# A change to a kernel

A Trainium2 kernel in raw Bass. Each change is traced through the code before it is run; then its result is given, and at the end why.

## The inputs

From the reference program:

~~~python
kernel_name = 'mk_seq_postln_d1_jaxref_r4_b46bf4'
~~~

The reference program's inputs, by name, type and shape:

~~~text
L0_attn_x: float32 [2, 2048, 256]
L0_attn_w_qkv: float32 [768, 256]
L0_attn_w_o: float32 [256, 256]
L0_attn_ln1_g: float32 [256]
L0_attn_ln1_b: float32 [256]
L0_attn_ln2_g: float32 [256]
L0_attn_ln2_b: float32 [256]
L0_attn_mlp_w1: float32 [1024, 256]
L0_attn_mlp_b1: float32 [1024]
L0_attn_mlp_w2: float32 [256, 1024]
L0_attn_mlp_b2: float32 [256]
L0_ffn_wqkv: float32 [2, 256, 1536]
L0_ffn_q_scale: float32 [2, 64]
L0_ffn_k_scale: float32 [2, 64]
L0_ffn_wo: float32 [2, 512, 256]
L0_ffn_ln_g: float32 [2, 256]
L0_ffn_ln_b: float32 [2, 256]
L0_ffn_w1: float32 [2, 256, 1364]
L0_ffn_b1: float32 [2, 1364]
L0_ffn_w2: float32 [2, 682, 256]
L0_ffn_b2: float32 [2, 256]
~~~

## The kernel

This version passes the check below. Parts that the changes do not touch are left out, as marked.

~~~python
from contextlib import ExitStack
import concourse.bass as bass
import numpy as np
from concourse import mybir
F32 = mybir.dt.float32
F32R = mybir.dt.float32r
ALU = mybir.AluOpType
ACT = mybir.ActivationFunctionType
AX = mybir.AxisListType
P = 128
B, SEQ, D = 2, 2048, 256
TOK = B * SEQ
NCH = TOK // P
U = 4
ITERS = NCH // U
KD = D // P
GT = 4 * P
NGRP = TOK // GT
LAYERS = 2
EPS = 1e-5
RING = 4
SPLIT = 8
MASKED = -1.0e30
BIG = 3.0e38
# ... lines 25 to 38 left out
    def head(self, p, i):
        row, tiles = p % self.HPT, 2 * (p // self.HPT)
        return (tiles + i) * self.HPT + row
ATT_A = Attention(heads=16, dim=16, rows=48, row_step=64, ahead=1)
ATT_B = Attention(heads=8, dim=64, rows=64, row_step=64, ahead=2)
class Mlp:
    def __init__(self, hidden, tile, gated):
        self.H, self.FT, self.gated = hidden, tile, gated
        self.NF = -(-hidden // tile)
        self.rows = [min(tile, hidden - tile * f) for f in range(self.NF)]
        self.IN = hidden * (2 if gated else 1)
        self.WCOLS = KD * self.IN + self.NF * D
MLP_A = Mlp(4 * D, P, False)
MLP_B = Mlp(int(D * 4 * 2 / 3), 114, True)
WA = max(ATT_A.WCOLS, ATT_B.WCOLS)
WM = max(MLP_A.WCOLS, MLP_B.WCOLS)
def build(nc, io):
    x_state = nc.dram_tensor("x_state", ((LAYERS + 1) * TOK, D), F32, kind="Internal").ap()
    x_state_sh = nc.dram_tensor("x_state_sh", ((LAYERS + 1) * (TOK + P), P), F32, kind="Internal").ap()
    x_mid = nc.dram_tensor("x_mid", (TOK, D), F32, kind="Internal").ap()
    x_mid_sh = nc.dram_tensor("x_mid_sh", (TOK + P, P), F32, kind="Internal").ap()
    ctx = ExitStack()
    with ctx:
        def sbuf(name, shape, dt=F32, at=ctx):
            return at.enter_context(nc.sbuf_tensor(name, shape, dt))
        def sem(name):
            return ctx.enter_context(nc.semaphore(name))
        bank = [ctx.enter_context(nc.psum_tensor(f"bank{i}", [P, 512], F32)) for i in range(8)]
# ... lines 67 to 137 left out
        hid = [sbuf(f"hid{i}", [P, GT], at=m_ctx) for i in range(RING)]
# ... lines 139 to 150 left out
        def sems(prefix, names):
            return {n: sem(f"{prefix}_{n}") for n in names.split()}
# ... lines 153 to 158 left out
        SA = sems("a", " ".join(n for n in att_names.split() if n not in
                                "k_proj q_squared k_squared norm2_part norm2_ready rnorm_ready rope_ready q_parts k_parts q_rot k_rot".split()))
        SB = sems("b", " ".join(n for n in att_names.split() if n not in
# ... lines 162 to 165 left out
        MA = sems("ma", " ".join(n for n in mlp_names.split() if n not in ("hid_ready", "u_lo_pool", "out_store")))
        MB = sems("mb", mlp_names)
        def next_mlp(c):
            return MLP_A if c is ATT_A else MLP_B
        def wait_apart(eng, *waits):
            values = [(s, v if isinstance(v, int) else eng.snap(v)) for s, v in waits]
            for _, v in values:
                if not isinstance(v, int):
                    eng.lower_val(v)
            eng.wait_ge(consts_set, 1)
            for s, v in values:
                eng.wait_ge(s, v)
# ... lines 178 to 191 left out
        def load_attention_weights(sp, which, splits):
            if splits is not None:
                sp.wait_ge(wm_split, splits * SPLIT)
            sp.dma_start(w_raw[:, 0:which.shape[-1]], which).then_inc(wa_loaded, 16)
        def load_mlp_weights(sp, which, splits):
            sp.wait_ge(wa_split, splits * SPLIT)
            sp.dma_start(w_raw[:, 0:which.shape[-1]], which).then_inc(wm_loaded, 16)
        def sp_attention(sp, c, S, layer):
            gated = c is ATT_B
            def load(n_local, slot):
                rows = bass.ds(n_local * P, P) if not isinstance(n_local, int) else slice(n_local * P, n_local * P + P)
                if c is ATT_A:
                    sp.dma_start(x_in[:, slot, 0:2, :].rearrange("p a d -> p (a d)"),
                                 io["x"][rows, :]).then_inc(S[f"load{slot}"], 16)
                    return
                srow = bass.ds(layer * TOK + n_local * P, P)
                hrow = bass.ds(layer * (TOK + P) + n_local * P, P)
                s = S[f"load{slot}"]
                sp.dma_start(x_in[:, slot, 0:3:2, :], x_state[srow, :].rearrange("p (a d) -> p a d", a=2)).then_inc(s, 16)
                sp.dma_start(x_in[:, slot, 1, :], x_state_sh[hrow, :]).then_inc(s, 16)
                sp.dma_start(rope_in[:, slot, :], io["rope"][rows, :]).then_inc(s, 16)
# ... lines 213 to 258 left out
        def sp_mlp(sp, c, S, layer, opening=False):
            def token_rows(ap, start, cols=slice(0, D)):
                r = bass.ds(start, GT) if not isinstance(start, int) else slice(start, start + GT)
                return ap[r, cols].rearrange("(c p) d -> p c d", p=P)
            def load_old(t_local, slot):
                sp.dma_start(g_old[slot][:], token_rows(io["x"] if c is MLP_A else x_state, t_local * GT)).then_inc(
                    S[f"old{slot}"], 16)
            def load(t_local, slot):
                s = S[f"load{slot}"]
                halves = [g_in[slot][:, :, i, :] for i in range(3)]
                if c is MLP_A:
                    sp.dma_start(g_in[slot][:, :, 0:2, :].rearrange("p c a d -> p c (a d)"),
                                 token_rows(x_mid, t_local * GT)).then_inc(s, 16)
                    return
                sp.dma_start(halves[0], token_rows(x_mid, t_local * GT, slice(0, P))).then_inc(s, 16)
                sp.dma_start(halves[1], token_rows(x_mid_sh, t_local * GT, slice(0, P))).then_inc(s, 16)
                sp.dma_start(halves[2], token_rows(x_mid, t_local * GT, slice(P, D))).then_inc(s, 16)
# ... lines 276 to 341 left out
        def product3(out, a_hi, a_lo, b_hi, b_lo, first, last):
            nc.tensor.matmul(out, a_hi, b_hi, start=first, stop=False)
            nc.tensor.matmul(out, a_hi, b_lo, start=False, stop=False)
            return nc.tensor.matmul(out, a_lo, b_hi, start=False, stop=last)
        def pe_attention(pe, c, S, layer):
# ... lines 347 to 369 left out
            def transpose_x(m, slot):
                if c is ATT_A:
                    pe.wait_ge(S["z_ready"], m + 1)
                    src = z[:, :]
                else:
                    pe.wait_ge(S[f"load{slot}"], load_count(c, m, slot))
                    src = x_in[:, slot, 0:2, :].rearrange("p a d -> p (a d)")
                for k in range(KD):
                    mm = nc.tensor.transpose(work[1][:, k * P:k * P + P], src[:, k * P:k * P + P], ident[:])
                mm.then_inc(S["xt_ready"], 1)
            def transpose_tiles(bank_, source, tile0, done):
                for i in range(4):
                    mm = nc.tensor.transpose(bank_[:, i * P:i * P + P], source[:, (tile0 + i) * P:(tile0 + i + 1) * P],
                                             ident[:])
                mm.then_inc(done, 1)
            def transpose_stack(n, part):
                if part == 0:
                    pe.wait_ge(S["qk_lo"], 2 * n + 2)
                elif part == 1:
                    pe.wait_ge(S["v_copied"], n + 1)
                else:
                    pe.wait_ge(S["kt_copied"], n * 2 + (part - 1))
                src = (k_stack if part < 2 else q_stack)[:].rearrange("p h s d -> p (h s d)").bitcast(F32)
                transpose_tiles(work[1 + part % 2], src, 4 * (part % 2), S["kt_ready" if part < 2 else "qt_ready"])
            def transpose_qk(n, projected):
                for i, (rotated, squared, done) in enumerate((("q_rot", "q_squared", "qt_ready"),
                                                              ("k_rot", "k_squared", "kt_ready"))):
                    if projected is not None:
                        pe.wait_ge(S[squared], projected + 1)
                    pe.wait_ge(S[rotated], n + 1)
                    transpose_tiles(work[1 + i], rot[i], 0, S[done])
# ... lines 401 to 414 left out
            def transpose_probs(g, p):
                pe.wait_ge(S["probs_ready"], g * c.NP + (p + 1))
                for i in range(4):
                    mm = nc.tensor.transpose(probs_t[p % 2][:, i * P:i * P + P], probs[p % 2][:, i * P:i * P + P],
                                             ident[:])
                mm.then_inc(S["pt_ready"], 1)
            def value_pair(g, e, p):
                by, k, per = evacuator(c, p)
                pe.wait_ge(S[by], g * per + (k + 1))
                for hh in range(2):
                    h = c.head(p, hh)
                    cols = slice(h * c.DH, h * c.DH + c.DH)
                    for blk, slot in ((0, (e - 1) % U), (1, e)):
                        i = 2 * hh + blk
                        mm = nc.tensor.matmul(heads_out[:, cols], pt[p % 2][:, i * P:i * P + P], v_tok[slot][:, cols],
                                              start=(blk == 0), stop=(blk == 1))
                mm.then_inc(S["pv_done"], 1)
            def output(g, more):
                pe.wait_ge(S["o_ready"], g + 1)
                if more[2] and c is ATT_B:
                    pe.wait_ge(S["v_copied"], g + 3)
                for k in range(c.KO):
                    mm = nc.tensor.transpose(work[0][:, k * P:k * P + P], o_tok[:, k * P:k * P + P], ident[:])
                mm.then_inc(S["ot_ready"], 1)
            def out_project(g):
                pe.wait_ge(S["o_hi"], g + 1)
                pe.wait_ge(S["o_lo"], g + 1)
                for k in range(c.KO):
                    mm = product3(work[0][:, 0:D], o_hi[:, k * P:k * P + P], o_lo[:, k * P:k * P + P],
                                  wo_hi[:, k, :], wo_lo[:, k, :], k == 0, k == c.KO - 1)
                mm.then_inc(S["wo_ready"], 1)
# ... lines 446 to 463 left out
            def step_a(g, e, j, g_local, more):
                for p in range(c.NP):
# ... lines 466 to 470 left out
                    if more[1]:
                        if p < 2:
                            project(g + 1, p)
                        elif p < 6:
                            transpose_stack(g + 1, p - 2)
                    if p == 0:
# ... lines 477 to 479 left out
                    else:
                        if p == 1 and more[-1]:
                            pe.wait_ge(S["o_ready"], g)
                        value_pair(g, e, p - 1)
                    if p == 2 and more[-1]:
                        output(g - 1, more)
                    if p == 4 and more[-1]:
                        out_project(g - 1)
                    if p == 6 and more[2]:
                        transpose_x(g + 2, (e + 2) % U)
                if not more[1]:
# ... lines 491 to 494 left out
            def step(g, e, j, g_local, more):
                n = g + c.AHEAD
                for p in range(c.NP):
                    transpose_probs(g, p)
                    if p + 2 < c.NP:
                        score_pair(g, e, p + 2)
                    if more[2] and p < 3:
                        project(n, p)
                    if p == 0:
# ... lines 504 to 510 left out
                    score_pair(g + 1, (e + 1) % U, 0)
                output(g, more)
                if more[1]:
                    score_pair(g + 1, (e + 1) % U, 1)
                if more[c.AHEAD + 1]:
                    transpose_x(n + 1, (e + c.AHEAD + 1) % U)
                if not more[1]:
                    pe_mlp(pe, next_mlp(c), MB, layer, opening=True)
                out_project(g)
            attention_loop(pe, c, layer, prologue, step_a if c is ATT_A else step)
            pe.wait_ge(S["y_ready"], NCH if layer is None else layer * NCH + NCH)
        def load_count(c, n, slot):
            per = 16 if c is ATT_A else 48
            return (n - slot) * (per // U) + per
        def evacuator(c, p):
            if c is ATT_A:
                return ("pt_dve", p // 2, 4) if p % 2 == 0 else ("pt_act", p // 2, 4)
            return ("pt_dve", 0, 1) if p == 0 else ("pt_act", p - 1, 3)
        def pe_mlp(pe, c, S, layer, opening=False):
            w1_hi = wm_hi[:, 0:KD * c.IN].rearrange("p (k n) -> p k n", k=KD)
            w1_lo = wm_lo[:, 0:KD * c.IN].rearrange("p (k n) -> p k n", k=KD)
            w2_hi = wm_hi[:, KD * c.IN:c.WCOLS].rearrange("p (k n) -> p k n", k=c.NF)
            w2_lo = wm_lo[:, KD * c.IN:c.WCOLS].rearrange("p (k n) -> p k n", k=c.NF)
            h_banks, xt_banks = bank[0:4], bank[4:6]
            y_banks = [bank[6:8], bank[2:4]]
            def transpose_z(t):
                pe.wait_ge(S["z_ready"], t + 1)
                for k in range(KD):
                    for i in range(4):
                        mm = nc.tensor.transpose(xt_banks[k][:, i * P:i * P + P], g_z[:, i, k * P:k * P + P], ident[:])
                mm.then_inc(S["xt_ready"], 1)
            def hidden(t, f, steady):
                r = c.rows[f]
                if c.gated:
                    if f >= 2:
                        pe.wait_ge(S["hid_ready"], t * c.NF + (f - 1))
                    elif f == 1 and steady:
                        pe.wait_ge(S["y_added"], t * 4)
                    targets = [(h_banks[(2 * f) % 4], c.H + f * c.FT), (h_banks[(2 * f + 1) % 4], f * c.FT)]
                else:
                    if f >= 4:
                        pe.wait_ge(S["gate_ready"], t * c.NF + (f - 3))
                    elif f == 2 and steady:
                        pe.wait_ge(S["y_added"], t * 4)
                    targets = [(h_banks[f % 4], f * c.FT)]
                for out, c0 in targets:
                    for k in range(KD):
                        mm = product3(out[0:r, :], w1_hi[:, k, c0:c0 + r], w1_lo[:, k, c0:c0 + r],
                                      g_h_hi[:, k, :], g_h_lo[:, k, :], k == 0, k == KD - 1)
                    mm.then_inc(S["in_ready"], 1)
            def down(t, half):
                for f in range(c.NF):
                    r = c.rows[f]
                    if half == 0:
                        pe.wait_ge(S["u_hi"], t * c.NF + (f + 1))
                        if c.gated:
                            pe.wait_ge(S[["u_lo_dve", "u_lo_pool"][f % 2]], t * 3 + (f // 2 + 1))
                        else:
                            pe.wait_ge(S["u_lo_dve"], t * c.NF + (f + 1))
                    for i in range(2):
                        ch = 2 * half + i
                        mm = product3(y_banks[half][i][:, 0:D], u_hi[0:r, f, ch * P:ch * P + P], u_lo[0:r, f, ch * P:ch * P + P],
                                      w2_hi[0:r, f, :], w2_lo[0:r, f, :], f == 0, f == c.NF - 1)
                mm.then_inc(S["y_ready"], 1)
            def group(t, more, steady=True):
                pe.wait_ge(S["h_hi"], t + 1)
                pe.wait_ge(S["h_lo"], t + 1)
                for f in range(c.NF):
                    hidden(t, f, steady)
                if more:
                    transpose_z(t + 1)
                down(t, 0)
                down(t, 1)
# ... lines 584 to 593 left out
        def _(pe):
            pe.wait_ge(consts_loaded, 16)
            pe_attention(pe, ATT_A, SA, None)
            pe_mlp(pe, MLP_A, MA, None)
            with pe.Fori(0, LAYERS) as layer:
                pe_attention(pe, ATT_B, SB, layer)
                pe_mlp(pe, MLP_B, MB, layer)
        def piece(cols, i):
            w = -(-cols // SPLIT)
            return slice(i * w, min(cols, i * w + w))
        def pieces_of_step(c, j, e):
            if not isinstance(j, int) or j < ITERS - 1:
                return []
            n = 4 if c is ATT_A else 3
            return list(range(n * e, min(SPLIT, n * e + n)))
        def split_low(eng, engine, lo, hi, hi_done, done, cols, i, before):
            eng.wait_ge(hi_done, before * SPLIT + (i + 1))
            at = piece(cols, i)
            engine.tensor_tensor(lo[:, at], w_raw[:, at], hi[:, at].bitcast(F32), ALU.subtract).then_inc(done, 1)
        def dve_attention(v, c, S, layer):
# ... lines 614 to 616 left out
            def heads(ap, n=None):
                return ap.rearrange("p (h d) -> p h d", d=c.DH)
            def layer_norm_stats(m, slot):
                v.wait_ge(S[f"load{slot}"], load_count(c, m, slot))
                nc.vector.bn_stats(stats[:], x_in[:, slot, 0:2, :].rearrange("p a d -> p (a d)")).then_inc(S["ln_stats"], 1)
                wait_apart(v, (S["ln_stats"], m + 1))
                nc.vector.bn_aggr(mean_var[:], stats[:]).then_inc(S["ln_aggr"], 1)
                v.wait_ge(S["ln_aggr"], m + 1)
                nc.vector.tensor_scalar_add(var_eps[:], mean_var[:, 1:2], EPS).then_inc(S["ln_var"], 1)
            def normalize(m, slot):
                v.wait_ge(S["ln_rstd"], m + 1)
                nc.vector.tensor_scalar(z[:], x_in[:, slot, 0:2, :].rearrange("p a d -> p (a d)"), mean_var[:, 0:1], rstd[:], ALU.subtract,
                                        ALU.mult).then_inc(S["z_ready"], 1)
            def h_transposed(m):
                v.wait_ge(S["xt_ready"], m + 1)
                if c is ATT_A:
                    for k in range(KD):
                        ins = nc.vector.tensor_scalar(h32[:, k * P:k * P + P], work[1][:, k * P:k * P + P],
                                                      vec_a[:, k:k + 1], vec_a[:, 2 + k:3 + k], ALU.mult, ALU.add)
                    ins.then_inc(S["h32_ready"], 1)
                else:
                    v.wait_ge(S["h_hi"], m + 1)
                    nc.vector.tensor_tensor(h_lo[:], work[1][:, 0:D], h_hi[:].bitcast(F32),
                                            ALU.subtract).then_inc(S["h_lo"], 1)
            def split_qk_low(n):
                v.wait_ge(S["qk_hi"], 2 * n + 2)
                q_src = work[1][:, 0:256].rearrange("p (h d) -> p h d", d=c.DH)
                k_src = work[1][:, 256:512].rearrange("p (h d) -> p h d", d=c.DH)
                nc.vector.scalar_tensor_tensor(q_stack[:, :, 2, :], q_src, c.DH ** -0.5, q_stack[:, :, 0, :].bitcast(F32),
                                               ALU.mult, ALU.subtract).then_inc(S["qk_lo"], 1)
                nc.vector.tensor_tensor(k_stack[:, :, 1, :], k_src, k_stack[:, :, 0, :].bitcast(F32),
                                        ALU.subtract).then_inc(S["qk_lo"], 1)
            def norms(n, i):
                v.wait_ge(S[["q_squared", "k_squared"][i]], n + 1)
                nc.vector.tensor_reduce(norm2[:, 8 * i:8 * i + 8], heads(squares[i][:]), AX.X,
                                        ALU.add).then_inc(S["norm2_part"], 1)
                if i == 1:
                    v.wait_ge(S["norm2_part"], 2 * n + 2)
                    nc.vector.tensor_scalar_max(norm2c[:], norm2[:], 1e-24).then_inc(S["norm2_ready"], 1)
            def rotate_q(n):
                v.wait_ge(S["rope_ready"], n + 1)
                v.wait_ge(S["q_squared"], n + 1)
                rotate(nc.vector, 0, S["q_parts"])
                v.wait_ge(S["q_parts"], 4 * n + 3)
                nc.vector.tensor_tensor(cos_part[0][:], cos_part[0][:], squares[0][:], ALU.add).then_inc(S["q_parts"], 1)
            def scale_rotated(n):
                for i, summed, done in ((0, "q_parts", "q_rot"), (1, "k_parts", "k_rot")):
                    v.wait_ge(S[summed], 4 * n + 4)
                    v.wait_ge(S["rnorm_ready"], n + 1)
                    r = rnorm[:, 8 * i:8 * i + 8].unsqueeze(2).to_broadcast([P, c.NH, c.DH])
                    nc.vector.tensor_tensor(heads(rot[i][:]), heads(cos_part[i][:]), r, ALU.mult).then_inc(S[done], 1)
            def copy_q_t(n, half=0):
                v.wait_ge(S["qt_ready"], n * c.TB + (half + 1))
                q_t = q_t_a if c is ATT_A else q_t_b
                nc.vector.tensor_copy(q_t[:, 4 * half:4 * half + 4, :].rearrange("p t q -> p (t q)"),
                                      work[1 + half][:]).then_inc(S["qt_copied"], 1)
            def mask_pair(g, e, p, it=None, first=False):
                waits = [(S["scores_ready"], g * c.NP + (p + 1))]
# ... lines 675 to 686 left out
            def copy_probs(g, p):
                by, k, per = evacuator(c, p)
                if by != "pt_dve":
                    return
                v.wait_ge(S["pt_ready"], g * c.NP + (p + 1))
                if p >= 2:
                    v.wait_ge(S["pv_done"], g * c.NP + (p - 1))
                nc.vector.tensor_copy(pt[p % 2][:], probs_t[p % 2][:]).then_inc(S["pt_dve"], 1)
            def normalize_heads(g, e):
                v.wait_ge(S["pv_done"], g * c.NP + c.NP)
                nc.vector.reciprocal(inv_sum[:, 0:c.NH], row_sum[:, e % 2, 0:c.NH]).then_inc(S["inv_ready"], 1)
                v.wait_ge(S["inv_ready"], g + 1)
                r = inv_sum[:, 0:c.NH].unsqueeze(2).to_broadcast([P, c.NH, c.DH])
                nc.vector.tensor_tensor(heads(o_tok[:, 0:c.OC]), heads(heads_out[:, 0:c.OC]), r,
                                        ALU.mult).then_inc(S["o_ready"], 1)
            def split_o(g):
                v.wait_ge(S["ot_ready"], g + 1)
                v.wait_ge(S["o_hi"], g + 1)
                nc.vector.tensor_tensor(o_lo[:, 0:c.OC], work[0][:, 0:c.OC], o_hi[:, 0:c.OC].bitcast(F32),
                                        ALU.subtract).then_inc(S["o_lo"], 1)
            def add_residual(g, e):
                v.wait_ge(S["wo_ready"], g + 1)
                per = 16 if c is ATT_A else 32
                v.wait_ge(S[f"store{e % 2}"], (g - e % 2) * (per // 2) + per)
                res = x_in[:, e, 0:2, :] if c is ATT_A else x_in[:, e, 0:3:2, :]
                nc.vector.tensor_tensor(y_out[:, e % 2, :].rearrange("p (a d) -> p a d", a=2),
                                        work[0][:, 0:D].rearrange("p (a d) -> p a d", a=2), res,
                                        ALU.add).then_inc(S["y_ready"], 1)
            def make_mask0(j):
                src = mask0_prev[:, j, :] if isinstance(j, int) else \
                    mask0_prev[:, bass.ds(j, 1), :].rearrange("p a k -> p (a k)")
                nc.vector.tensor_copy(mask0[:, 0:P], src).then_inc(S["mask0_ready"], 1)
            def prologue(base):
                v.wait_ge(S["params"], 64 if layer is None else layer * 64 + 64)
# ... lines 721 to 817 left out
        def rotate(engine, i, done):
            x = qk[i][:].rearrange("p (h d) -> p h d", d=64)
            half = 32
            def table(a, lo, hi):
                return rope[:, a, lo:hi].unsqueeze(1).to_broadcast([P, 8, hi - lo])
            engine.tensor_tensor(cos_part[i][:].rearrange("p (h d) -> p h d", d=64), x, table(2 * i, 0, 64),
                                 ALU.mult).then_inc(done, 1)
            s = squares[i][:].rearrange("p (h d) -> p h d", d=64)
            engine.tensor_tensor(s[:, :, 0:half], x[:, :, half:64], table(2 * i + 1, 0, half), ALU.mult).then_inc(done, 1)
            engine.tensor_tensor(s[:, :, half:64], x[:, :, 0:half], table(2 * i + 1, half, 64), ALU.mult).then_inc(done, 1)
        def m_load_count(c, t, slot):
            per = 16 if c is MLP_A else 48
            return (t - slot) * (per // 2) + per
        def dve_mlp(v, c, S, layer, opening=None):
            vec = vec_a if c is MLP_A else vec_b
            g0c = 4 if c is MLP_A else 0
            def ln_in(slot, i):
                return g_in[slot][:, i, 0:2, :].rearrange("p a d -> p (a d)")
            def norm_stats(t, slot):
                v.wait_ge(S[f"load{slot}"], m_load_count(c, t, slot))
                for i in range(4):
                    ins = nc.vector.bn_stats(g_stats[:, i, :], ln_in(slot, i))
                ins.then_inc(S["stats"], 1)
                wait_apart(v, (S["stats"], t + 1))
                for i in range(4):
                    ins = nc.vector.bn_aggr(g_mv[:, i, :], g_stats[:, i, :])
                ins.then_inc(S["aggr"], 1)
                v.wait_ge(S["aggr"], t + 1)
                nc.vector.tensor_scalar_add(g_ve[:], g_mv[:, :, 1], EPS).then_inc(S["var"], 1)
            def normalize(t, slot):
                v.wait_ge(S["rstd"], t + 1)
                for i in range(4):
                    ins = nc.vector.tensor_scalar(g_z[:, i, :], ln_in(slot, i), g_mv[:, i, 0:1],
                                                  g_rstd[:, i:i + 1], ALU.subtract, ALU.mult)
                ins.then_inc(S["z_ready"], 1)
            def gain_bias(t):
                v.wait_ge(S["xt_ready"], t + 1)
                for k in range(KD):
                    nc.vector.tensor_scalar(g_h32[:, k, :], bank[4 + k][:], vec[:, g0c + k:g0c + k + 1],
                                            vec[:, g0c + 2 + k:g0c + 3 + k], ALU.mult, ALU.add).then_inc(S["h32_ready"], 1)
            def value(t, f):
                r = c.rows[f]
                v.wait_ge(S["in_ready"], t * (2 * c.NF) + (2 * f + 2))
                v.wait_ge(S["gate_ready"], t * c.NF + (f + 1))
                if f >= RING:
                    v.wait_ge(S["u_hi"], t * c.NF + (f - RING + 1))
                    v.wait_ge(S[["u_lo_dve", "u_lo_pool"][f % 2]], t * 3 + ((f - RING) // 2 + 1))
                nc.vector.scalar_tensor_tensor(hid[f % RING][0:r, :], bank[(2 * f + 1) % 4][0:r, :], vec[0:r, 4 + f:5 + f],
                                               gate[f % RING][0:r, :], ALU.add, ALU.mult).then_inc(S["hid_ready"], 1)
            def low(t, f):
                r = c.rows[f]
                src = hid if c.gated else gate
                v.wait_ge(S["u_hi"], t * c.NF + (f + 1))
                if c.gated:
                    v.wait_ge(S["hid_ready"], t * c.NF + (f + 1))
                nc.vector.tensor_tensor(u_lo[0:r, f, :], src[f % RING][0:r, :], u_hi[0:r, f, :].bitcast(F32),
                                        ALU.subtract).then_inc(S["u_lo_dve"], 1)
            def second_product(t, slot):
                v.wait_ge(S["res_ready"], t + 1)
                if c is MLP_B:
                    v.wait_ge(S["store"], t * 32 + 32)
                for i in range(4):
                    if i % 2 == 0:
                        v.wait_ge(S["y_ready"], t * 2 + (i // 2 + 1))
                    y = bank[(6, 7, 2, 3)[i]]
                    nc.vector.tensor_tensor(g_new[:, i, :], y[:, 0:D], g_sum[slot][:, i, :],
                                            ALU.add).then_inc(S["y_added"], 1)
                v.wait_ge(S["y_added"], t * 4 + 4)
                v.wait_ge(S[f"old{slot}"], (t - slot) * 8 + 16)
                nc.vector.tensor_tensor(g_sum[slot][:], g_new[:], g_old[slot][:], ALU.add).then_inc(S["f_sum"], 1)
            def finish_stats(t, slot):
                v.wait_ge(S["f_sum"], t + 1)
                for i in range(4):
                    ins = nc.vector.bn_stats(f_stats[:, i, :], g_sum[slot][:, i, :])
                ins.then_inc(S["f_stats"], 1)
                wait_apart(v, (S["f_stats"], t + 1))
                for i in range(4):
                    ins = nc.vector.bn_aggr(f_mv[:, i, :], f_stats[:, i, :])
                ins.then_inc(S["f_aggr"], 1)
                v.wait_ge(S["f_aggr"], t + 1)
                nc.vector.tensor_scalar_add(f_ve[:], f_mv[:, :, 1], EPS).then_inc(S["f_var"], 1)
            def finish(t, slot):
                if c is MLP_A:
                    v.wait_ge(S["store"], t * 32 + 32)
                else:
                    v.wait_ge(S["out_store"], t * 16 + 16)
                v.wait_ge(S["f_rstd"], t + 1)
                for i in range(4):
                    ins = nc.vector.tensor_scalar(g_fin[:, i, :], g_sum[slot][:, i, :], f_mv[:, i, 0:1],
                                                  f_rstd[:, i:i + 1], ALU.subtract, ALU.mult)
                ins.then_inc(S["fin_ready"], 1)
            def group(t, slot, more, steady=True):
                for f in range(c.NF):
                    if c.gated:
                        value(t, f)
                        if f % 2 == 0:
                            low(t, f)
                    else:
                        low(t, f)
                    if f == 0 and steady:
                        finish_stats(t - 1, 1 - slot)
                    if f == 1 and steady:
                        finish(t - 1, 1 - slot)
                    if f == 2 and more:
                        norm_stats(t + 1, 1 - slot)
                    if f == 4 and more:
                        normalize(t + 1, 1 - slot)
                if more:
                    gain_bias(t + 1)
                second_product(t, slot)
            base = 0 if layer is None else v.snap(layer * NGRP)
            if opening == 0:
                norm_stats(base, 0)
            if opening == 1:
                normalize(base, 0)
            if opening == 2:
                v.wait_ge(S["params"], 16 if layer is None else layer * 32 + 32)
                gain_bias(base)
            if opening is not None:
                return
            group(base, 0, True, False)
            with v.Fori(0, NGRP // 2 - 1) as i:
                t0 = v.snap(i * 2 + 1) if layer is None else v.snap(layer * NGRP + i * 2 + 1)
                for e in range(2):
                    group(t0 + e, 1 - e, True)
            group(base + (NGRP - 1), 1, False)
            finish_stats(base + (NGRP - 1), 1)
            finish(base + (NGRP - 1), 1)
        @block.vector
        def _(v):
            nc.vector.memset(zero_row[:], 0.0)
            nc.vector.memset(minus_half[:], -0.5).then_inc(consts_set, 1)
            dve_attention(v, ATT_A, SA, None)
            dve_mlp(v, MLP_A, MA, None)
            with v.Fori(0, LAYERS) as layer:
                dve_attention(v, ATT_B, SB, layer)
                dve_mlp(v, MLP_B, MB, layer)
        def split_high(a, hi, loaded, hi_done, cols, i, before):
            a.wait_ge(loaded, before * 16 + 16)
            at = piece(cols, i)
            nc.scalar.activation(hi[:, at], w_raw[:, at], ACT.Copy).then_inc(hi_done, 1)
        def act_attention(a, c, S, layer):
# ... lines 960 to 963 left out
            def split_mlp_high(i):
                split_high(a, wm_hi, wm_loaded, wm_hi_done, next_mlp(c).WCOLS, i,
                           0 if layer is None else layer + 1)
            def h_high(m):
                if c is ATT_A:
                    a.wait_ge(S["h32_ready"], m + 1)
                    nc.scalar.activation(h_hi[:], h32[:], ACT.Copy).then_inc(S["h_hi"], 1)
                else:
                    a.wait_ge(S["xt_ready"], m + 1)
                    nc.scalar.activation(h_hi[:], work[1][:, 0:D], ACT.Copy).then_inc(S["h_hi"], 1)
            def copy_qkv(n, slot, part, steady=True):
                if c is ATT_A:
                    if part == 0:
                        a.wait_ge(S["q_proj"], n + 1)
                        for i, scale, out in ((0, c.DH ** -0.5, q_stack[:, :, 0:2, :]), (1, 1.0, k_stack[:, :, 0:3:2, :])):
                            src = work[1][:, i * 256:i * 256 + 256].rearrange("p (h d) -> p h d", d=c.DH)
                            nc.scalar.activation(out, src.unsqueeze(2).to_broadcast([P, c.NH, 2, c.DH]), ACT.Copy,
                                                 scale=scale).then_inc(S["qk_hi"], 1)
                    elif part == 1:
                        a.wait_ge(S["v_proj"], n + 1)
                        nc.scalar.activation(v_tok[slot][:, 0:c.OC], work[2][:, 0:c.OC], ACT.Copy).then_inc(S["v_copied"], 1)
# ... lines 985 to 992 left out
                else:
                    a.wait_ge(S["v_proj"], n + 1)
                    nc.scalar.activation(v_tok[slot][:], work[0][:], ACT.Copy).then_inc(S["v_copied"], 1)
            def copy_k_t(n, slot, half=0):
                a.wait_ge(S["kt_ready"], n * c.TB + (half + 1))
                src = work[(1 + half) if c is ATT_A else 2][:].rearrange("p (t q) -> p t q", q=P)
                rows = slice(4 * half, 4 * half + 4)
                if slot == U - 1:
                    nc.scalar.activation(k_t[:, rows, 0:P], src, ACT.Copy)
                nc.scalar.activation(k_t[:, rows, (slot + 1) * P:(slot + 2) * P], src, ACT.Copy).then_inc(S["kt_copied"], 1)
            def exponentials(g, e, p, first=False):
                a.wait_ge(S["masked_ready"], g * c.NP + (p + 1))
                if p >= 2 or not first:
                    a.wait_ge(S["pt_ready"], g * c.NP + (p - 1))
                for hh in range(2):
                    h = c.head(p, hh)
                    cols = slice(hh * 256, hh * 256 + 256)
                    ins = nc.scalar.activation(probs[p % 2][:, cols], masked[p % 2][:, cols], ACT.Exp,
                                               bias=neg_max[:, h:h + 1], scale=-1.0, accum_out=row_sum[:, e % 2, h:h + 1])
                ins.then_inc(S["probs_ready"], 1)
            def copy_probs(g, p):
                by, k, per = evacuator(c, p)
                if by != "pt_act":
                    return
                a.wait_ge(S["pt_ready"], g * c.NP + (p + 1))
                if p >= 2:
                    a.wait_ge(S["pv_done"], g * c.NP + (p - 1))
                nc.scalar.activation(pt[p % 2][:], probs_t[p % 2][:], ACT.Copy).then_inc(S["pt_act"], 1)
            def o_high(g):
                a.wait_ge(S["ot_ready"], g + 1)
                nc.scalar.activation(o_hi[:, 0:c.OC], work[0][:, 0:c.OC], ACT.Copy).then_inc(S["o_hi"], 1)
# ... lines 1024 to 1042 left out
            def step_a(g, e, j, g_local, more):
                ns = (e + 1) % U
                for p in range(c.NP):
                    copy_probs(g, p)
                    if p + 2 < c.NP:
                        exponentials(g, e, p + 2)
                    elif more[1]:
                        exponentials(g + 1, ns, p + 2 - c.NP)
                    if more[1]:
                        if p < 2:
                            copy_qkv(g + 1, ns, p)
                        elif p < 4:
                            copy_k_t(g + 1, ns, p - 2)
                    if p == 2 and more[-1]:
                        o_high(g - 1)
                    if 2 <= p < 2 + len(pieces_of_step(c, j, e)):
                        split_mlp_high(pieces_of_step(c, j, e)[p - 2])
                    if p == 6 and more[2]:
                        h_high(g + 2)
                if not more[1]:
                    o_high(g)
                    act_mlp(a, next_mlp(c), MA, layer, opening=True)
            def step(g, e, j, g_local, more):
                n, ns = g + 2, (e + 2) % U
                for p in range(c.NP):
                    copy_probs(g, p)
                    if p + 2 < c.NP:
                        exponentials(g, e, p + 2)
                    if more[2] and p < 3:
                        copy_qkv(n, ns, p)
                    if p < len(pieces_of_step(c, j, e)):
# ... lines 1074 to 1079 left out
                if more[3]:
                    h_high(g + 3)
                if more[1]:
                    exponentials(g + 1, e + 1, 1)
                else:
                    act_mlp(a, next_mlp(c), MB, layer, opening=True)
            attention_loop(a, c, layer, prologue, step_a if c is ATT_A else step)
        def act_mlp(a, c, S, layer, opening=False):
            vec, b0 = (vec_a, 8) if c is MLP_A else (vec_b, 10)
            def h_high(t):
                a.wait_ge(S["h32_ready"], t * KD + KD)
                nc.scalar.activation(g_h_hi[:], g_h32[:], ACT.Copy).then_inc(S["h_hi"], 1)
            def gates(t, f):
                r = c.rows[f]
                if c.gated:
                    a.wait_ge(S["in_ready"], t * (2 * c.NF) + (2 * f + 1))
                    if f >= RING:
                        a.wait_ge(S["hid_ready"], t * c.NF + (f - RING + 1))
                    src = bank[(2 * f) % 4]
                else:
                    a.wait_ge(S["in_ready"], t * c.NF + (f + 1))
                    if f >= RING:
                        a.wait_ge(S["u_lo_dve"], t * c.NF + (f - RING + 1))
                    src = bank[f % 4]
                nc.scalar.activation(gate[f % RING][0:r, :], src[0:r, :], ACT.Gelu,
                                     bias=vec[0:r, b0 + f:b0 + f + 1]).then_inc(S["gate_ready"], 1)
            def high(t, f):
                r = c.rows[f]
                src = hid if c.gated else gate
                a.wait_ge(S["hid_ready"] if c.gated else S["gate_ready"], t * c.NF + (f + 1))
                if f == 0:
                    pass
                nc.scalar.activation(u_hi[0:r, f, :], src[f % RING][0:r, :], ACT.Copy).then_inc(S["u_hi"], 1)
            def group(t, more, splits=False):
                gates(t, 0)
                for f in range(c.NF):
                    if f + 1 < c.NF:
                        gates(t, f + 1)
                    high(t, f)
                    for i in range(2 * f, min(SPLIT, 2 * f + 2)) if splits else []:
                        split_high(a, wa_hi, wa_loaded, wa_hi_done, ATT_B.WCOLS, i, 1 if layer is None else layer + 2)
                if more:
                    h_high(t + 1)
# ... lines 1123 to 1131 left out
        def _(a):
            act_attention(a, ATT_A, SA, None)
            act_mlp(a, MLP_A, MA, None)
            with a.Fori(0, LAYERS) as layer:
                act_attention(a, ATT_B, SB, layer)
                act_mlp(a, MLP_B, MB, layer)
        def pool_attention(pool, c, S, layer):
            def set_start(base):
                wait_apart(pool, (S["load0"], 16 if layer is None else layer * (48 * ITERS) + 48))
                if c is ATT_B:
                    nc.gpsimd.memset(k_t_b[:, :, 0:P], 0.0).then_inc(S["phase_set"], 1)
                else:
                    nc.gpsimd.memset(q_stack[:].rearrange("p h s d -> p (h s d)").bitcast(F32), 0.0)
                    nc.gpsimd.memset(k_stack[:].rearrange("p h s d -> p (h s d)").bitcast(F32), 0.0).then_inc(
                        S["phase_set"], 1)
                nc.gpsimd.memset(v_tok[U - 1][:], 0.0).then_inc(S["phase_set"], 1)
            def inverse_std(m):
                pool.wait_ge(S["ln_var"], m + 1)
                nc.gpsimd.tensor_tensor(rstd[:], var_eps[:], minus_half[:, 0:1], ALU.pow).then_inc(S["ln_rstd"], 1)
            def h_low(m):
                pool.wait_ge(S["h_hi"], m + 1)
                nc.gpsimd.tensor_tensor(h_lo[:], h32[:], h_hi[:].bitcast(F32), ALU.subtract).then_inc(S["h_lo"], 1)
            def tables(n, slot, steady):
                pool.wait_ge(S[f"load{slot}"], load_count(c, n, slot))
                if steady:
                    pool.wait_ge(S["q_parts"], 4 * n)
                    pool.wait_ge(S["k_parts"], 4 * n)
                nc.gpsimd.tensor_tensor(rope[:].rearrange("p a d -> p (a d)"), rope_in[:, slot, :],
                                        rope_scale[:].rearrange("p a d -> p (a d)"), ALU.mult).then_inc(S["rope_ready"], 1)
            def rotate_k(n, steady):
                if steady:
                    pool.wait_ge(S["k_rot"], n)
                pool.wait_ge(S["rope_ready"], n + 1)
                pool.wait_ge(S["k_squared"], n + 1)
                pool.wait_ge(S["norm2_part"], 2 * n + 2)
                rotate(nc.gpsimd, 1, S["k_parts"])
                pool.wait_ge(S["norm2_ready"], n + 1)
                nc.gpsimd.tensor_tensor(rnorm[:], norm2c[:], minus_half[:], ALU.pow).then_inc(S["rnorm_ready"], 1)
                pool.wait_ge(S["k_parts"], 4 * n + 3)
                nc.gpsimd.tensor_tensor(cos_part[1][:], cos_part[1][:], squares[1][:], ALU.add).then_inc(S["k_parts"], 1)
# ... lines 1172 to 1184 left out
            def step(g, e, j, g_local, more):
                if c is ATT_A:
                    if more[2]:
                        inverse_std(g + 2)
                        h_low(g + 2)
                elif more[2]:
                    tables(g + 2, (e + 2) % U, True)
                    rotate_k(g + 2, True)
                for i in pieces_of_step(c, j, e):
                    split_low(pool, nc.gpsimd, wm_lo, wm_hi, wm_hi_done, wm_split,
                              next_mlp(c).WCOLS, i, 0 if layer is None else layer + 1)
            attention_loop(pool, c, layer, prologue, step)
        def pool_mlp(pool, c, S, layer):
            def inverse_std(t):
                pool.wait_ge(S["var"], t + 1)
                nc.gpsimd.tensor_tensor(g_rstd[:], g_ve[:], minus_half[:, 0:4], ALU.pow).then_inc(S["rstd"], 1)
            def h_low(t):
                pool.wait_ge(S["h_hi"], t + 1)
                nc.gpsimd.tensor_tensor(g_h_lo[:], g_h32[:], g_h_hi[:].bitcast(F32), ALU.subtract).then_inc(S["h_lo"], 1)
            def residual(t, slot, steady):
                pool.wait_ge(S[f"load{slot}"], m_load_count(c, t, slot))
                if steady:
                    pool.wait_ge(S["fin_ready"], t - 1)
                src = g_in[slot][:, :, 0:2, :] if c is MLP_A else g_in[slot][:, :, 0:3:2, :]
                for i in range(2):
                    half = slice(i * P, i * P + P)
                    ins = nc.gpsimd.tensor_tensor(g_sum[slot][:, :, half], src[:, :, i, :],
                                                  row_b2[:, half].unsqueeze(1).to_broadcast([P, 4, P]), ALU.add)
                ins.then_inc(S["res_ready"], 1)
            def low(t, f):
                r = c.rows[f]
                pool.wait_ge(S["u_hi"], t * c.NF + (f + 1))
                nc.gpsimd.tensor_tensor(u_lo[0:r, f, :], hid[f % RING][0:r, :], u_hi[0:r, f, :].bitcast(F32),
                                        ALU.subtract).then_inc(S["u_lo_pool"], 1)
            def inverse_std_behind(t):
                pool.wait_ge(S["f_var"], t + 1)
                nc.gpsimd.tensor_tensor(f_rstd[:], f_ve[:], minus_half[:, 0:4], ALU.pow).then_inc(S["f_rstd"], 1)
            def group(t, slot, more, before=True, steady=True):
                if before:
                    inverse_std_behind(t - 1)
                if c.gated:
                    low(t, 1)
                    low(t, 3)
                if more:
                    inverse_std(t + 1)
                residual(t, slot, steady)
                if c.gated:
                    low(t, 5)
                if more:
                    h_low(t + 1)
            base = 0 if layer is None else pool.snap(layer * NGRP)
            inverse_std(base)
            h_low(base)
            pool.wait_ge(S["params"], 16 if layer is None else layer * 32 + 32)
            group(base, 0, True, False, False)
            group(base + 1, 1, True, True, False)
            with pool.Fori(0, NGRP // 2 - 2) as i:
                t0 = pool.snap(i * 2 + 2) if layer is None else pool.snap(layer * NGRP + i * 2 + 2)
                for e in range(2):
                    group(t0 + e, e, True)
            group(base + (NGRP - 2), 0, True)
            for i in range(SPLIT):
                split_low(pool, nc.gpsimd, wa_lo, wa_hi, wa_hi_done, wa_split, ATT_B.WCOLS, i,
                          1 if layer is None else layer + 2)
            group(base + (NGRP - 1), 1, False)
            inverse_std_behind(base + (NGRP - 1))
        @block.gpsimd
        def _(pool):
            pool_attention(pool, ATT_A, SA, None)
            pool_mlp(pool, MLP_A, MA, None)
            with pool.Fori(0, LAYERS) as layer:
                pool_attention(pool, ATT_B, SB, layer)
                pool_mlp(pool, MLP_B, MB, layer)
def contraction_tiles(w, tile=P):
    k, n = w.shape
    tiles = -(-k // tile)
    out = np.zeros((P, tiles, n), np.float32)
    for i in range(tiles):
        part = w[i * tile:(i + 1) * tile]
        out[:part.shape[0], i] = part
    return out.reshape(P, tiles * n)
def columns(*vectors_and_tiles):
    cols = []
    for vec, tile in vectors_and_tiles:
        for i in range(0, len(vec), tile):
            col = np.zeros(P, np.float32)
            col[:len(vec[i:i + tile])] = vec[i:i + tile]
            cols.append(col)
    out = np.zeros((P, 16), np.float32)
    out[:, :len(cols)] = np.stack(cols, 1)
    return out
def window_masks(first_key):
    q, k = np.arange(P)[:, None], np.arange(2 * P)[None, :]
    full = np.where((k >= q + first_key) & (k <= q + P), 0.0, MASKED).astype(np.float32)
    first = np.repeat(full[:, None, :P], ITERS, 1)
    first[:, ::ITERS // B] = MASKED
    return full, np.ascontiguousarray(first)
def rope_tables():
    dim, window, qk_scale = ATT_B.DH, P, 8.0
    half = np.arange(0, dim, 2, dtype=np.float32)
    inv_freq = (np.float32(1.0) / np.float32(10000.0) ** (half / np.float32(dim))).astype(np.float32)
    t = np.arange(SEQ, dtype=np.float32)
    freqs = t[:, None] * inv_freq[None, :]
    cos, sin = np.cos(freqs), np.sin(freqs)
    base = ((half + np.float32(0.4 * dim)) / np.float32(1.4 * dim)).astype(np.float32)
    power = ((t - SEQ // 2) / np.float32(window // 2)).astype(np.float32)
    scale = np.power(base[None, :], power[:, None]).astype(np.float32)
# ... lines 1292 to 1294 left out
    return np.tile(np.concatenate(parts, 1).astype(np.float32), (B, 1))
def kernel(L0_attn_x, L0_attn_w_qkv, L0_attn_w_o, L0_attn_ln1_g, L0_attn_ln1_b, L0_attn_ln2_g, L0_attn_ln2_b,
# ... lines 1297 to 1307 left out
    def swap(s):
        return np.concatenate([s[ATT_B.DH // 2:], s[:ATT_B.DH // 2]])
    H = MLP_B.H
# ... lines 1311 to 1332 left out
    for name, arr in data.items():
        arrays[f"in_{name}"] = np.ascontiguousarray(arr)
        io[name] = nc.dram_tensor(f"in_{name}", arrays[f"in_{name}"].shape, F32, kind="ExternalInput").ap()
    io["out"] = nc.dram_tensor("out_x", (TOK, D), F32, kind="ExternalOutput").ap()
# ... lines 1337 to 1340 left out
~~~

## The check

Each version is built for the chip and then run in the instruction-level simulator with its race detector on. The run must end, and the outputs must be finite and agree with the reference within bounds. A version can fail by a data race, a semaphore race, a deadlock, NaN or inf, wrong values, a read of memory that it has not written, or a refusal by the build. The simulator fills memory that was never written with NaN and refuses most reads of bytes that still belong to an earlier tile. The race detector takes semaphore waits and drains, with what follows from them, as order. Queue order serves between TensorE's matmuls and transposes, except in the row-tile case below; on another engine it does not order a compute instruction's write after an earlier compute instruction's read, whatever the distance. It also counts as data races, when nothing orders them, two engines on one PSUM bank and 32-partition quadrant, reads included; two matmuls from different row tiles of one tiling mode into one bank and quadrant; and two Pool instructions in which different Q7 cores both read or both write the same 16 partitions, the cores being counted from each operand's start partition. A wait on an engine's compute instruction covers its earlier compute instructions. Most reads of SBUF or PSUM bytes last written under another tensor's name are refused, padding included.

## Change 1, to the kernel above

~~~diff
--- before.py
+++ after.py
@@ -526,12 +526,15 @@
             if c is ATT_A:
                 return ("pt_dve", p // 2, 4) if p % 2 == 0 else ("pt_act", p // 2, 4)
             return ("pt_dve", 0, 1) if p == 0 else ("pt_act", p - 1, 3)
+        HIDDEN_BANKS = (0, 1, 6, 7, 2, 3)
+        def hidden_bank(c, f, part=0):
+            return bank[HIDDEN_BANKS[(2 * f + part if c.gated else f) % 6]]
         def pe_mlp(pe, c, S, layer, opening=False):
             w1_hi = wm_hi[:, 0:KD * c.IN].rearrange("p (k n) -> p k n", k=KD)
             w1_lo = wm_lo[:, 0:KD * c.IN].rearrange("p (k n) -> p k n", k=KD)
             w2_hi = wm_hi[:, KD * c.IN:c.WCOLS].rearrange("p (k n) -> p k n", k=c.NF)
             w2_lo = wm_lo[:, KD * c.IN:c.WCOLS].rearrange("p (k n) -> p k n", k=c.NF)
-            h_banks, xt_banks = bank[0:4], bank[4:6]
+            xt_banks = bank[4:6]
             y_banks = [bank[6:8], bank[2:4]]
             def transpose_z(t):
                 pe.wait_ge(S["z_ready"], t + 1)
@@ -541,24 +544,26 @@
                 mm.then_inc(S["xt_ready"], 1)
             def hidden(t, f, steady):
                 r = c.rows[f]
+                per = 2 if c.gated else 1
+                if per * f >= 6:
+                    pe.wait_ge(S["hid_ready" if c.gated else "gate_ready"], t * c.NF + (f - 6 // per + 1))
+                elif per * f in (2, 4) and steady:
+                    pe.wait_ge(S["y_added"], t * 4 - (4 - per * f))
                 if c.gated:
-                    if f >= 2:
-                        pe.wait_ge(S["hid_ready"], t * c.NF + (f - 1))
-                    elif f == 1 and steady:
-                        pe.wait_ge(S["y_added"], t * 4)
-                    targets = [(h_banks[(2 * f) % 4], c.H + f * c.FT), (h_banks[(2 * f + 1) % 4], f * c.FT)]
-                else:
-                    if f >= 4:
-                        pe.wait_ge(S["gate_ready"], t * c.NF + (f - 3))
-                    elif f == 2 and steady:
-                        pe.wait_ge(S["y_added"], t * 4)
-                    targets = [(h_banks[f % 4], f * c.FT)]
+                    targets = [(hidden_bank(c, f, 0), c.H + f * c.FT), (hidden_bank(c, f, 1), f * c.FT)]
+                else:
+                    targets = [(hidden_bank(c, f), f * c.FT)]
                 for out, c0 in targets:
                     for k in range(KD):
                         mm = product3(out[0:r, :], w1_hi[:, k, c0:c0 + r], w1_lo[:, k, c0:c0 + r],
                                       g_h_hi[:, k, :], g_h_lo[:, k, :], k == 0, k == KD - 1)
                     mm.then_inc(S["in_ready"], 1)
             def down(t, half):
+                if half == 0:
+                    if c.gated:
+                        pe.wait_ge(S["hid_ready"], t * c.NF + 5)
+                    else:
+                        pe.wait_ge(S["gate_ready"], t * c.NF + 4)
                 for f in range(c.NF):
                     r = c.rows[f]
                     if half == 0:
@@ -862,7 +867,7 @@
                 if f >= RING:
                     v.wait_ge(S["u_hi"], t * c.NF + (f - RING + 1))
                     v.wait_ge(S[["u_lo_dve", "u_lo_pool"][f % 2]], t * 3 + ((f - RING) // 2 + 1))
-                nc.vector.scalar_tensor_tensor(hid[f % RING][0:r, :], bank[(2 * f + 1) % 4][0:r, :], vec[0:r, 4 + f:5 + f],
+                nc.vector.scalar_tensor_tensor(hid[f % RING][0:r, :], hidden_bank(c, f, 1)[0:r, :], vec[0:r, 4 + f:5 + f],
                                                gate[f % RING][0:r, :], ALU.add, ALU.mult).then_inc(S["hid_ready"], 1)
             def low(t, f):
                 r = c.rows[f]
@@ -914,16 +919,15 @@
                             low(t, f)
                     else:
                         low(t, f)
-                    if f == 0 and steady:
-                        finish_stats(t - 1, 1 - slot)
-                    if f == 1 and steady:
-                        finish(t - 1, 1 - slot)
-                    if f == 2 and more:
+                    if f == 1 and more:
                         norm_stats(t + 1, 1 - slot)
-                    if f == 4 and more:
+                    if f == 3 and more:
                         normalize(t + 1, 1 - slot)
                 if more:
                     gain_bias(t + 1)
+                if steady:
+                    finish_stats(t - 1, 1 - slot)
+                    finish(t - 1, 1 - slot)
                 second_product(t, slot)
             base = 0 if layer is None else v.snap(layer * NGRP)
             if opening == 0:
@@ -1095,12 +1099,11 @@
                     a.wait_ge(S["in_ready"], t * (2 * c.NF) + (2 * f + 1))
                     if f >= RING:
                         a.wait_ge(S["hid_ready"], t * c.NF + (f - RING + 1))
-                    src = bank[(2 * f) % 4]
                 else:
                     a.wait_ge(S["in_ready"], t * c.NF + (f + 1))
                     if f >= RING:
                         a.wait_ge(S["u_lo_dve"], t * c.NF + (f - RING + 1))
-                    src = bank[f % 4]
+                src = hidden_bank(c, f)
                 nc.scalar.activation(gate[f % RING][0:r, :], src[0:r, :], ACT.Gelu,
                                      bias=vec[0:r, b0 + f:b0 + f + 1]).then_inc(S["gate_ready"], 1)
             def high(t, f):
@@ -1220,18 +1223,19 @@
                 pool.wait_ge(S["f_var"], t + 1)
                 nc.gpsimd.tensor_tensor(f_rstd[:], f_ve[:], minus_half[:, 0:4], ALU.pow).then_inc(S["f_rstd"], 1)
             def group(t, slot, more, before=True, steady=True):
-                if before:
-                    inverse_std_behind(t - 1)
                 if c.gated:
                     low(t, 1)
-                    low(t, 3)
                 if more:
                     inverse_std(t + 1)
+                if c.gated:
+                    low(t, 3)
                 residual(t, slot, steady)
                 if c.gated:
                     low(t, 5)
                 if more:
                     h_low(t + 1)
+                if before:
+                    inverse_std_behind(t - 1)
             base = 0 if layer is None else pool.snap(layer * NGRP)
             inverse_std(base)
             h_low(base)
~~~

### Trace

1. Hunks in order.
- `HIDDEN_BANKS = (0, 1, 6, 7, 2, 3)` and `hidden_bank` are added, and `h_banks` goes.
- `hidden` gets a ring of six banks and new waits on `hid_ready`, `gate_ready` and `y_added`.
- `down`, half 0, gets a wait on `hid_ready` or `gate_ready`.
- `value` reads its bank through `hidden_bank(c, f, 1)`.
- DVE `group`: `norm_stats` moves from f=2 to f=1 and `normalize` from f=4 to f=3. `finish_stats(t-1)` and `finish(t-1)` move behind `gain_bias(t+1)`.
- `gates` reads `hidden_bank(c, f)`.
- Pool `group`: `inverse_std(t+1)` moves ahead of `low(t, 3)`, and `inverse_std_behind(t-1)` moves to the end.

2. Do writer and readers agree on banks? MLP_A has NF=8, so f=0..7 uses 0,1,6,7,2,3,0,1. MLP_B has hidden 682 and tile 114, so NF=6 and the pairs are (0,1),(6,7),(2,3),(0,1),(6,7),(2,3). `gates` takes part 0, whose `in_ready` wait is 2f+1. `value` takes part 1 after 2f+2. All three sites call one function, so the mapping agrees. Each target is one 512-column fp32 bank, as before.

3. Is a bank free when it is reused inside a group? MLP_B f=3 waits for `hid_ready` t*6+1, so `value(t,0)` has read bank 1; that value itself waited for `gate_ready`, so the gate has read bank 0. For f=4 the count is t*6+2 and for f=5 t*6+3, which match pairs 1 and 2. MLP_A f=6 waits for `gate_ready` t*8+1 (bank 0) and f=7 for t*8+2 (bank 1). The formula `f - 6 // per + 1` parses as f-3+1 and f-6+1, as needed.

4. Banks 6,7,2,3 also hold the `y` sums. `second_product` adds i=0..3 from banks 6,7,2,3, incrementing `y_added` each time. At per*f=2 the wait is t*4-2: with t=1 it is 2, so banks 6 and 7 of group 0 are read. At per*f=4 it is t*4, covering 2 and 3. MLP_A f=3 and f=5 come behind those waits on the PE queue. For layer-based t the count includes earlier layers' groups, so it holds there too.

5. Can `down` overwrite hidden data not yet read? Half 0 writes banks 6 and 7. In MLP_B their last hidden user is f=4, and `t * c.NF + 5` waits for `value(t,4)`. In MLP_A it is f=3, and `t * c.NF + 4` waits for that gate. Half 1 writes 2 and 3, after half 0 waited for `u_hi` through f=NF-1; that follows every gate and value. Banks 0 and 1 at the next group's f=0 are covered by the same `u_hi` waits.

6. First group, `steady` False: banks 6,7,2,3 may carry attention data. `pe_attention` ends on `y_ready` for every chunk. The final residual follows `out_project`, which waited for `o_hi` and `o_lo`, and the earlier DVE and ACT reads precede those on their engines. Only `transpose_z` is known to run in the opening, on banks 4 and 5; the opening's own lines are left out.

7. Does the earlier normalisation close a circle? Gated group t, on DVE: value 0, low 0, value 1, `norm_stats(t+1)`, value 2, low 2, value 3, `normalize(t+1)`. The last needs Pool's `inverse_std(t+1)`, behind `low(t,1)`, which needs `u_hi` 2. ACT reaches `high(t,1)` after `gates(t,2)`, which needs PE `hidden(t,2)`, whose wait is `y_added` t*4 from the previous group. Value 1 is already issued. PE then does `transpose_z(t+1)` after hidden 5, which needs `hid_ready` 3, and only afterwards waits for value 4. No circle.

8. Does the later finishing close one? DVE `finish(t-1)` needs `f_rstd`, which Pool computes after `h_low(t+1)`. That needs ACT `h_high(t+1)`, fed by `gain_bias(t+1)`, which now precedes `finish_stats` on DVE. Pool's `residual(t)` needs `fin_ready` t-1, thus `finish(t-2)`, in DVE group t-1. Pool's `low(t,5)` needs value 5, which needs `low(t,1)` and, behind `normalize(t+1)` on DVE, `inverse_std(t+1)`, both ahead of it on Pool. `second_product(t)` needs `residual(t)`, already ahead of `inverse_std_behind`. The chain moves forward. In the last group `more` is False and the same order stands.

9. Reuse of statistics, since DVE queue order does not protect a write after a read. `f_mv` is rewritten by `finish_stats(t-1)` after `finish(t-2)` read it; between them `second_product(t-1)` waits for its own `y_added` t*4, covering those reads. `f_rstd` is rewritten after Pool's wait for `f_var` t, incremented by a DVE instruction behind `finish(t-2)`. `g_mv` is rewritten after `gain_bias(t)` waited for `xt_ready`, which follows `z_ready`. `g_rstd` is covered by the `var` wait. `g_new` in `second_product(t)` is written after `finish_stats(t-1)` waited for `f_sum` t, now just before it.

10. `g_sum`: `finish(t-1)` now reads the other slot late in group t. Pool's `residual(t+1)` rewrites that slot and waits for `fin_ready` t, which is exactly that finish. `residual(base+1)` has no steady wait, but its slot has no reader yet in this MLP; for a later layer, `inverse_std(base)` waits for a `var` behind the previous layer's DVE work.

11. `g_in` and stores: SP's main order in `sp_mlp` is left out. `norm_stats(t+1)` now precedes `finish(t-1)`, where before it followed. If SP issued the store of t-1 ahead of the load of t+1, that queue would block. The printed lines do not show such an order. `normalize(t)` still precedes `residual(t)` through `inverse_std(t+1)`'s `var` wait, so a release by `res_ready` still covers it.

12. `split_low` for the next weights stands before Pool's last group. Its preceding group now ends with `inverse_std_behind(NGRP-3)`, which DVE feeds in group NGRP-2 without needing Pool's later work. The ACT group that raises `wa_hi_done` is left out, but the old order needed `f_rstd` at f=1 of the last group, a stricter demand than the new one.

13. PSUM collisions: the Trainium skill's PSUM page says two engines on one bank and quadrant collide, reads included. ACT's gate and DVE's value take different banks of a pair, or different pairs. DVE's y reads of 6,7,2,3 are separated from PE by step 4, and follow all gates of t through `y_ready`.

14. Weighing: no fault follows from the printed lines. The riskiest new access is `down(t, 0)` writing banks 6 and 7 over hidden data, closed by `pe.wait_ge(S["hid_ready"], t * c.NF + 5)` and its MLP_A twin. What remains is the unprinted SP order of step 11, which could only show as a hang. The forecast is that the version passes.

Verdict before the run: it passes the check (chance of passing: 72 in 100).

### Result

The version passed the check.

## Why change 1 passed

A near version failed with a data race:

~~~text
PsumBankConflict: PSUM bank conflict (core 0): PE WRITE(bank6) and the earlier Activation READ(bank6) both use PSUM bank 6, partitions 0-31, and nothing orders them: the earlier instruction is Activation instruction #1029 and engine PE is only synchronized with Activation instructions through #1028.
Prior Instruction I-8852 : ACT Activation wait:S[ma_in_ready]>=59 out=[dt.float32@gate2_set:[[512, 128], [1, 512]]] in=[dt.float32@bank6_set:[[512, 128], [1, 512]], dt.float32@vec_a_set+10:[[16, 128], [1, 1]], 1, 0] func=ActivationFunctionType.Gelu  update:S[ma_gate_ready]++1
[cut]
~~~

From that version to this one:

~~~diff
--- before.py
+++ after.py
@@ -560,6 +560,9 @@
                     mm.then_inc(S["in_ready"], 1)
             def down(t, half):
-                if half == 0 and c.gated:
-                    pe.wait_ge(S["hid_ready"], t * c.NF + 5)
+                if half == 0:
+                    if c.gated:
+                        pe.wait_ge(S["hid_ready"], t * c.NF + 5)
+                    else:
+                        pe.wait_ge(S["gate_ready"], t * c.NF + 4)
                 for f in range(c.NF):
                     r = c.rows[f]
~~~

The riskiest point is that banks 6 and 7 now serve both hidden tiles and the first-half `y` sums, through `HIDDEN_BANKS = (0, 1, 6, 7, 2, 3)`. In MLP_A, banks 6 and 7 hold f=2 and f=3. `down(t, 0)` writes both at its first f, where its own old waits cover only `u_hi` and `u_lo_dve` at t*8+1. In groups with `more`, the `z_ready` wait of `transpose_z(t+1)` stands before it, and that follows `low(t, 3)` on DVE, hence the gates of f=0 to 3; the last group, t=7, has no such wait.

ACT's order is gates 0, gates 1, high 0, gates 2, so `u_hi` for f=0 does not cover gates 2. The line that closes this is `pe.wait_ge(S["gate_ready"], t * c.NF + 4)`, which covers the gates of f=0 to 3.

The near version lacked that branch for the ungated MLP. In its message `ma_in_ready` >= 59 is 7*8+2+1, so t=7, f=2, bank 6. PE was synchronized through Activation #1028, likely high of f=0, and #1029 is the next gate. The PE write is likely the first product of `down(7, 0)`.

The rule, stated in the message and on the PSUM page, is that two engines on one bank and quadrant need an order, reads included. Before the change hidden tiles used banks 0 to 3 only, so banks 6 and 7 never met a gate. MLP_B has its own wait, t*6+5, in both versions.

On a chip. No chip run of this version is shown, and a pass in the simulator leaves that open.

The trace in hindsight. Step 5 decided it: it named banks 6 and 7, their last hidden users (f=3 in MLP_A, f=4 in MLP_B) and both waits, and the near run confirms the MLP_A half. Step 6 rested partly on left-out lines for the attention banks and the opening, step 11 on SP's unprinted order, and step 12 on the unprinted calls of ACT's `group`. The pass settles, for the simulator, the hang doubted in step 11 and the order in step 12.

To carry over. When a PSUM ring is widened onto banks that another product also writes, check for each variant (gated and ungated) that the first write of that product waits for the last reader of every shared bank, not only for its operands.
